# A change to a kernel

A Trainium2 kernel in raw Bass. Each change is traced through the code before it is run; then its result is given, and at the end why.

## The inputs

The reference program's inputs, by name, type and shape:

~~~text
dense_ctx: float32 [1024, 16]
ids: int32 [1024, 39]
tbl_0: float32 [12500, 16]
tbl_1: float32 [1250, 16]
tbl_2: float32 [125000, 16]
tbl_3: float32 [1250, 16]
tbl_4: float32 [1000, 16]
tbl_5: float32 [12500, 16]
tbl_6: float32 [12500, 16]
tbl_7: float32 [125000, 16]
tbl_8: float32 [1000, 16]
tbl_9: float32 [12500, 16]
tbl_10: float32 [1000, 16]
tbl_11: float32 [125000, 16]
tbl_12: float32 [1250, 16]
tbl_13: float32 [1250, 16]
tbl_14: float32 [1250, 16]
tbl_15: float32 [1000, 16]
tbl_16: float32 [12500, 16]
tbl_17: float32 [1250, 16]
tbl_18: float32 [12500, 16]
tbl_19: float32 [125000, 16]
tbl_20: float32 [12500, 16]
tbl_21: float32 [1250, 16]
tbl_22: float32 [125000, 16]
tbl_23: float32 [1000, 16]
tbl_24: float32 [1000, 16]
tbl_25: float32 [1250, 16]
tbl_26: float32 [1000, 16]
tbl_27: float32 [125000, 16]
tbl_28: float32 [125000, 16]
tbl_29: float32 [1250, 16]
tbl_30: float32 [1250, 16]
tbl_31: float32 [1000, 16]
tbl_32: float32 [125000, 16]
tbl_33: float32 [125000, 16]
tbl_34: float32 [1250, 16]
tbl_35: float32 [1000, 16]
tbl_36: float32 [1250, 16]
tbl_37: float32 [1000, 16]
tbl_38: float32 [125000, 16]
W_top1: float32 [400, 512]
b_top1: float32 [512]
W_top2: float32 [512, 256]
b_top2: float32 [256]
W_top3: float32 [256, 1]
L0_rec_W0: float32 [128, 1521]
L0_rec_b0: float32 [128]
L0_rec_W1: float32 [128, 4992]
L0_rec_b1: float32 [128]
L0_rec_W2: float32 [128, 4992]
L0_rec_b2: float32 [128]
~~~

## The kernel

This version passes the check below.

~~~python
from contextlib import ExitStack
import concourse.bass as bass
from concourse import mybir
F32 = mybir.dt.float32
F32R = mybir.dt.float32r
I32 = mybir.dt.int32
ALU = mybir.AluOpType
ACT = mybir.ActivationFunctionType
AX = mybir.AxisListType
P = 128
BATCH, F, D, H = 1024, 39, 16, 128
TB = P // D
TILES = P // TB
GT = 4
GROUPS = TILES // GT
BLOCKS = BATCH // P
SHIFTS = 21
SPC = 3
CH = SHIFTS // SPC
KC = SPC * F
XW = F + SHIFTS - 1
XBW = XW + F + 1
FP = F + 1
JB = 4
FILLS = -(-F // JB)
YB = 4
ACT_FILLS = (0, 2, 4, 5, 7, 9)
DVE_FILLS = (1, 3, 6, 8)
NADD = 12
PART_A, PART_B = 2 * NADD, 2 * NADD + 1
A0, A1 = PART_B + 1, PART_B + 9
BIAS = F + 2
SLOTS = F + 3
L1D, L2D = 512, 256
HALF = 512
GATHER_TILES = 12
def slot(j):
    return j if j < PART_A else j + 2
def view(base, dims):
    return bass.AP(tensor=base.tensor, offset=base.offset, ap=[list(base.ap[0])] + dims)
def tr_index(g, k):
    return 9 * g + k + (4 if g == GROUPS - 1 else 0)
TR_ROWS = 9 * (GROUPS - 1)
TR_BLOCK = 9 * GROUPS + 4
def tr(B, n):
    return B * TR_BLOCK + (n + 1 + TR_BLOCK - TR_ROWS)
def tr_before(B, n, by):
    return B * TR_BLOCK + (n + 1 + TR_BLOCK - TR_ROWS - by)
def group(B, g):
    return B * GROUPS + (g + 2)
def pairs(B, g, u):
    return B * TILES + (GT * g + u + 5)
def tile(B, t):
    return B * TILES + (t + 2)
def fill(B, t, i):
    return B * (TILES * FILLS) + (t * FILLS + i + 1)
def used(B, t, fills, i):
    return B * (TILES * len(fills)) + ((t + 1) * len(fills) + fills.index(i) + 1)
def program(nc, a, out):
    with ExitStack() as ctx:
        def sb(name, shape, dt=F32):
            return ctx.enter_context(nc.sbuf_tensor(name, shape, dt))
        def psum(name, shape):
            return ctx.enter_context(nc.psum_tensor(name, shape, F32))
        def sem(name):
            return ctx.enter_context(nc.semaphore(name))
        ident = sb("ident", [P, P])
        mask = sb("mask", [P, TB])
        w0 = sb("w0", [KC, CH, H])
        w1hi = sb("w1hi", [P, F * H], F32R)
        w1lo = sb("w1lo", [P, F * H], F32R)
        w2 = sb("w2", [P, F, H])
        wt1 = sb("wt1", [P, 3, L1D])
        wt1d = sb("wt1d", [D, L1D])
        wt2 = sb("wt2", [P, L1D // P, L2D])
        wt3 = sb("wt3", [P, L2D // P])
        biases = sb("biases", [P, 2])
        biases_d = sb("biases_d", [P, 2])
        bt1 = sb("bt1", [P, L1D // P])
        bt2 = sb("bt2", [P, L2D // P])
        ids = sb("ids", [P, BLOCKS + 1, F], I32)
        ids_now = sb("ids_now", [P, F], I32)
        rows = sb("rows", [P, F, D])
        x0t = sb("x0t", [P, P, D])
        x0 = sb("x0", [P, 2, GT, XBW])
        pair = sb("pair", [P, 2, SHIFTS * F])
        pair_t = sb("pair_t", [KC, CH, GT * P])
        x1hi = sb("x1hi", [P, 2, GT * P], F32R)
        x1lo = sb("x1lo", [P, 2, GT * P], F32R)
        prod = sb("prod", [P, 2, SLOTS, H])
        x2 = sb("x2", [P, 2, H])
        diag = sb("diag", [P, 2, TB, FP])
        G = sb("G", [P, FP, P])
        z1 = sb("z1", [P, BATCH + GT * TB])
        z2 = sb("z2", [P, BATCH + P])
        z3 = sb("z3", [P, BATCH + P])
        dense = sb("dense", [D, BATCH])
        w1raw = prod[:, 0, 0:F, :].rearrange("p j h -> p (j h)")
        w0b = pair_t[:, :, 0:H]
        h1 = prod[:, 0, 0:L1D // P * BATCH // H, :].rearrange("p (m a) h -> p m (a h)", m=L1D // P)
        h2 = prod[:, 1, 0:L2D // P * BATCH // H, :].rearrange("p (m a) h -> p m (a h)", m=L2D // P)
        yrow = x0t[0:1, 0:BATCH // D, :].rearrange("p b d -> p (b d)")
        Y = psum("Y", [P, YB, 512])
        TR = psum("TR", [P, 2, 512])
        X1P = psum("X1P", [P, 512])
        GZ = psum("GZ", [P, 512])
        GP = GZ[:, 0:TB * FP]
        ZP = GZ[:, 384:512]
        ids_in = sem("ids_in")
        consts_in = sem("consts_in")
        w0_in = sem("w0_in")
        w1_in = sem("w1_in")
        rest_in = sem("rest_in")
        stored = sem("stored")
        gathered = sem("gathered")
        ids_copied = sem("ids_copied")
        w0_ready = sem("w0_ready")
        w1hi_ready = sem("w1hi_ready")
        w1lo_ready = sem("w1lo_ready")
        bias_ready = sem("bias_ready")
        ones_ready = sem("ones_ready")
        x0t_zeroed = sem("x0t_zeroed")
        G_zeroed = sem("G_zeroed")
        tr_full = sem("tr_full")
        tr_copied = sem("tr_copied")
        pairs_ready = sem("pairs_ready")
        x1_full = sem("x1_full")
        x1hi_ready = sem("x1hi_ready")
        x1lo_ready = sem("x1lo_ready")
        y_full = sem("y_full")
        y_act = sem("y_act")
        y_dve = sem("y_dve")
        added = sem("added")
        part_ready = sem("part_ready")
        x2_ready = sem("x2_ready")
        diag_ready = sem("diag_ready")
        g_full = sem("g_full")
        g_copied = sem("g_copied")
        z2_copied = sem("z2_copied")
        z3_full = sem("z3_full")
        z3_copied = sem("z3_copied")
        z1_done = sem("z1_done")
        h1_full = sem("h1_full")
        h1_ready = sem("h1_ready")
        h2_full = sem("h2_full")
        h2_ready = sem("h2_ready")
        y_row_full = sem("y_row_full")
        y_row = sem("y_row")
        block = ctx.enter_context(nc.Block())
        @block.sync
        def _(sp):
            sp.dma_start(ids[:, :, :], a["ids"]).then_inc(ids_in, 16)
            sp.dma_start(w1raw, a["w1"]).then_inc(w1_in, 16)
            sp.dma_start(ident[:, :], a["ident"]).then_inc(consts_in, 16)
            sp.dma_start(mask[:, :], a["mask"]).then_inc(consts_in, 16)
            sp.dma_start(biases[:, :], a["biases"]).then_inc(consts_in, 16)
            sp.dma_start(w0[:, :, :], a["w0a"]).then_inc(w0_in, 16)
            sp.dma_start(w0b, a["w0b"]).then_inc(w0_in, 16)
            for q in range(2):
                sp.dma_start(prod[:, q, BIAS, :], a["b1"].to_broadcast([P, H])).then_inc(rest_in, 16)
            sp.dma_start(w2[:, :, :], a["w2"]).then_inc(rest_in, 16)
            sp.dma_start(wt1[:, :, :], a["wt1"]).then_inc(rest_in, 16)
            sp.dma_start(wt1d[:, :], a["wt1d"]).then_inc(rest_in, 16)
            sp.dma_start(wt2[:, :, :], a["wt2"]).then_inc(rest_in, 16)
            sp.dma_start(wt3[:, :], a["wt3"]).then_inc(rest_in, 16)
            sp.dma_start(bt1[:, :], a["bt1"]).then_inc(rest_in, 16)
            sp.dma_start(bt2[:, :], a["bt2"]).then_inc(rest_in, 16)
            sp.dma_start(dense[:, :], a["dense"]).then_inc(rest_in, 16)
            sp.wait_ge(y_row, 2)
            sp.dma_start(out.rearrange("b o -> o b"), yrow).then_inc(stored, 16)
            sp.wait_ge(stored, 16)
        REST = 10 * 16
        @block.gpsimd
        def _(pool):
            def gather(f):
                pool.indirect_dma_start(
                    out=rows[:, f, :], out_offset=None, in_=a[f"tbl_{f}"],
                    in_offset=bass.IndirectOffsetOnAxis(ap=ids_now[:, f:f + 1], axis=0),
                ).then_inc(gathered, 16)
            def next_ids(B):
                pool.tensor_copy(ids_now[:, :], ids[:, bass.ds(B + 1, 1), :].rearrange("p o f -> p (o f)")
                                 ).then_inc(ids_copied, 1)
            pool.memset(x0t[:, :, :], 0.0).then_inc(x0t_zeroed, 1)
            pool.wait_ge(ids_in, 16)
            pool.tensor_copy(ids_now[:, :], ids[:, 0, :]).then_inc(ids_copied, 1)
            pool.wait_ge(ids_copied, 1)
            for f in range(F):
                gather(f)
            pool.memset(x0[:, :, :, XBW - 1:XBW], 1.0).then_inc(ones_ready, 1)
            pool.memset(prod[:, 1, 0:BIAS, :], 0.0).then_inc(added, 1)
            pool.memset(G[:, :, :], 0.0).then_inc(G_zeroed, 1)
            pool.memset(diag[:, 1, :, :], 0.0).then_inc(diag_ready, 1)
            pool.wait_ge(consts_in, 48)
            pool.wait_ge(ones_ready, 1)
            with pool.Fori(0, BLOCKS) as B:
                for t in range(TILES):
                    g, u, q = t // GT, t % GT, t % 2
                    if u == 0:
                        pool.wait_ge(tr_copied, tr(B, tr_index(g - 1, 0)) if g else tr(B - 1, tr_index(GROUPS - 1, 0)))
                    pool.wait_ge(g_full, B * TILES + t)
                    if t == 1:
                        pool.wait_ge(ids_copied, B + 2)
                    xs = x0[:, g % 2, u, XW:XBW]
                    pool.tensor_tensor(diag[:, q, :, :], view(xs, [[0, TB], [1, FP]]),
                                       view(mask[:, :], [[1, TB], [0, FP]]), ALU.mult).then_inc(diag_ready, 1)
                    if t == 0:
                        pool.wait_ge(gathered, (B + 1) * (16 * F))
                        pool.wait_ge(tr_full, tr(B - 1, TR_ROWS + 3))
                        next_ids(B)
                    if 0 < t < GATHER_TILES:
                        for f in range(F * (t - 1) // (GATHER_TILES - 1), F * t // (GATHER_TILES - 1)):
                            gather(f)
                    pool.wait_ge(y_act, used(B, t, ACT_FILLS, 5))
                    pool.wait_ge(y_dve, used(B, t, DVE_FILLS, 3))
                    pool.tensor_tensor(prod[:, q, NADD:2 * NADD, :], prod[:, q, 0:NADD, :],
                                       prod[:, q, NADD:2 * NADD, :], ALU.add).then_inc(added, 1)
            pool.wait_ge(gathered, (BLOCKS + 1) * (16 * F))
        @block.tensor
        def _(pe):
            def rows_ready(B, q):
                if q == 0:
                    pe.wait_ge(gathered, (B + 2) * (16 * F))
                if not (isinstance(B, int) and q < 2):
                    pe.wait_ge(tr_copied, tr_before(B, TR_ROWS + q, 2))
            def turn_rows(B, q):
                n = TR_ROWS + q
                for e in range(4):
                    mm = pe.transpose(TR[0:F, n % 2, P * e:P * e + P], rows[:, :, 4 * q + e], ident[:, :])
                mm.then_inc(tr_full, 1)
            def turn_x0(B, g):
                n = tr_index(g, 0)
                if g == GROUPS - 1:
                    pe.wait_ge(tr_copied, tr(B, TR_ROWS + 3))
                else:
                    pe.wait_ge(tr_copied, tr_before(B, n, 2))
                lo = (g + 1) % GROUPS * GT
                for u in range(GT):
                    mm = pe.transpose(TR[:, n % 2, P * u:P * u + P],
                                      x0t[:, (lo + u) * TB:(lo + u + 1) * TB, :].rearrange("f b d -> f (b d)"),
                                      ident[:, :])
                mm.then_inc(tr_full, 1)
            def turn_pairs(B, g, u):
                pe.wait_ge(pairs_ready, pairs(B, g, u))
                for half, chunks in enumerate((range(0, 4), range(4, CH))):
                    n = tr_index(g, 1 + 2 * u + half)
                    pe.wait_ge(tr_copied, tr_before(B, n, 2))
                    for c in chunks:
                        mm = pe.transpose(TR[0:KC, n % 2, P * (c - chunks[0]):P * (c - chunks[0]) + P],
                                          pair[:, u % 2, KC * c:KC * c + KC], ident[:, :])
                    mm.then_inc(tr_full, 1)
            def cin1(B, g, c):
                if c == 0:
                    pe.wait_ge(tr_copied, tr(B, tr_index(g, 2 * GT)))
                    pe.wait_ge(x1lo_ready, B * (2 * GROUPS) + (2 * (g + 1)))
                mm = pe.matmul(X1P[:, :], w0[:, c, :], pair_t[:, c, :], start=(c == 0), stop=(c == CH - 1))
                if c == CH - 1:
                    mm.then_inc(x1_full, 1)
            def cin2(B, t, i):
                g, u = t // GT, t % GT
                if u == 0 and i == 0:
                    pe.wait_ge(x1hi_ready, group(B, g - 1))
                    pe.wait_ge(x1lo_ready, B * (2 * GROUPS) + (2 * g + 1))
                tb, ib = (t, i - YB) if i >= YB else (t - 1, i - YB + FILLS)
                if ib in ACT_FILLS:
                    pe.wait_ge(y_act, used(B, tb, ACT_FILLS, ib))
                else:
                    pe.wait_ge(y_dve, used(B, tb, DVE_FILLS, ib))
                lo, hi = JB * H * i, min(JB * H * (i + 1), F * H)
                y = Y[:, (t * FILLS + i) % YB, 0:hi - lo]
                xh = x1hi[:, g % 2, P * u:P * u + P]
                xl = x1lo[:, g % 2, P * u:P * u + P]
                pe.matmul(y, xh, w1hi[:, lo:hi], start=True, stop=False)
                pe.matmul(y, xh, w1lo[:, lo:hi], start=False, stop=False)
                if t == (GROUPS - 1) * GT and i < 4:
                    rows_ready(B, i)
                pe.matmul(y, xl, w1hi[:, lo:hi], start=False, stop=True).then_inc(y_full, 1)
            def cin3_g(B, t):
                pe.wait_ge(x2_ready, tile(B, t))
                pe.wait_ge(diag_ready, tile(B, t))
                pe.wait_ge(g_copied, B * TILES + (t + 1))
                pe.matmul(GP, x2[:, t % 2, :], diag[:, t % 2, :, :].rearrange("p b j -> p (b j)"),
                          start=True, stop=True).then_inc(g_full, 1)
            def cin3_z(B, j):
                if j == 0:
                    pe.wait_ge(g_copied, B * TILES + 1)
                mm = pe.matmul(ZP, w2[:, j, :], G[:, j, :], start=(j == 0), stop=(j == F - 1))
                if j == F - 1:
                    mm.then_inc(z3_full, 1)
            pe.wait_ge(consts_in, 48)
            for q in range(4):
                rows_ready(-1, q)
                turn_rows(-1, q)
            turn_x0(-1, GROUPS - 1)
            for u in range(GT):
                turn_pairs(-1, GROUPS - 1, u)
            pe.wait_ge(w0_ready, 1)
            for c in range(CH):
                cin1(-1, GROUPS - 1, c)
            pe.wait_ge(w1hi_ready, 1)
            pe.wait_ge(w1lo_ready, 1)
            pe.wait_ge(rest_in, REST)
            pe.wait_ge(G_zeroed, 1)
            with pe.Fori(0, BLOCKS) as B:
                for t in range(TILES):
                    g, u = t // GT, t % GT
                    for i in range(FILLS):
                        cin2(B, t, i)
                        if u == 0:
                            if g == GROUPS - 1 and i < 4:
                                turn_rows(B, i)
                            if i == 6:
                                turn_x0(B, g)
                        if u == 1 and i == 6:
                            turn_pairs(B, g, 0)
                        if u == 2 and i in (0, 4, 8):
                            turn_pairs(B, g, 1 + i // 4)
                        if u == 3 and 1 <= i <= CH:
                            cin1(B, g, i - 1)
                        if t == 1 and i < 8:
                            for j in range(5 * i, min(5 * i + 5, F)):
                                cin3_z(B, j)
                        if i == 8:
                            if t == 1:
                                pe.wait_ge(z3_copied, B + 1)
                            cin3_g(B, t - 1)
            cin3_g(BLOCKS, -1)
            for j in range(F):
                cin3_z(BLOCKS, j)
            pe.wait_ge(z1_done, 1)
            for n in range(BATCH // HALF):
                s = HALF * n
                for m in range(L1D // P):
                    if n:
                        pe.wait_ge(h1_ready, L1D // P * (n - 1) + m + 1)
                    w = slice(P * m, P * m + P)
                    pe.matmul(Y[:, m, :], wt1d[:, w], dense[:, s:s + HALF], start=True, stop=False)
                    pe.matmul(Y[:, m, :], wt1[:, 0, w], z1[:, s:s + HALF], start=False, stop=False)
                    if n == 0 and m == 0:
                        pe.wait_ge(z2_copied, BLOCKS + 1)
                    pe.matmul(Y[:, m, :], wt1[:, 1, w], z2[:, P + s:P + s + HALF], start=False, stop=False)
                    if n == 0 and m == 0:
                        pe.wait_ge(z3_copied, BLOCKS + 1)
                    pe.matmul(Y[:, m, :], wt1[:, 2, w], z3[:, P + s:P + s + HALF], start=False,
                              stop=True).then_inc(h1_full, 1)
            for n in range(BATCH // HALF):
                s = HALF * n
                pe.wait_ge(h1_ready, L1D // P * (n + 1))
                for m in range(L2D // P):
                    if n:
                        pe.wait_ge(h2_ready, m + 1)
                    for k in range(L1D // P):
                        mm = pe.matmul(TR[:, m, :], wt2[:, k, P * m:P * m + P], h1[:, k, s:s + HALF],
                                       start=(k == 0), stop=(k == L1D // P - 1))
                    mm.then_inc(h2_full, 1)
            for n in range(BATCH // HALF):
                pe.wait_ge(h2_ready, L2D // P * (n + 1))
                for k in range(L2D // P):
                    mm = pe.matmul([X1P, GZ][n][0:1, :], wt3[:, k:k + 1], h2[:, k, HALF * n:HALF * (n + 1)],
                                   start=(k == 0), stop=(k == L2D // P - 1))
                mm.then_inc(y_row_full, 1)
        @block.scalar
        def _(act):
            def rows_out(B, q):
                n = TR_ROWS + q
                act.wait_ge(tr_full, tr(B, n))
                act.activation(x0t[0:F, :, 4 * q:4 * q + 4].rearrange("f b e -> f e b"),
                               TR[0:F, n % 2, :].rearrange("f (e b) -> f e b", e=4), ACT.Copy).then_inc(tr_copied, 1)
            def x0_out(B, g):
                n = tr_index(g, 0)
                act.wait_ge(tr_full, tr(B, n))
                if not isinstance(B, int):
                    act.wait_ge(diag_ready, tile(B, GT * g - 1))
                    act.wait_ge(y_dve, used(B, GT * g - 1, DVE_FILLS, DVE_FILLS[-1]))
                src = TR[:, n % 2, :].rearrange("p (u f) -> p u f", u=GT)[:, :, 0:F]
                dst = x0[:, (g + 1) % 2, :, :]
                act.activation(dst[:, :, 0:F], src, ACT.Copy)
                act.activation(dst[:, :, F:XW], src[:, :, 0:XW - F], ACT.Copy)
                act.activation(dst[:, :, XW:XW + F], src, ACT.Copy).then_inc(tr_copied, 1)
            def pairs_out(B, g, u):
                if u == 0 and not isinstance(B, int):
                    act.wait_ge(x1_full, B * GROUPS + (g + 1))
                for half, (c, d) in enumerate(((0, 4), (4, CH))):
                    n = tr_index(g, 1 + 2 * u + half)
                    act.wait_ge(tr_full, tr(B, n))
                    act.activation(pair_t[:, c:d, P * u:P * u + P],
                                   TR[0:KC, n % 2, 0:P * (d - c)].rearrange("p (c n) -> p c n", n=P),
                                   ACT.Copy).then_inc(tr_copied, 1)
            def x1_out(B, g):
                act.wait_ge(x1_full, group(B, g))
                act.activation(x1hi[:, (g + 1) % 2, :], X1P[:, :], ACT.Identity,
                               bias=biases[:, 0:1]).then_inc(x1hi_ready, 1)
            def multiply(B, t, i):
                g, u = t // GT, t % GT
                act.wait_ge(y_full, fill(B, t, i))
                for j in range(JB * i, min(JB * (i + 1), F)):
                    k = j - JB * i
                    ins = act.activation(prod[:, t % 2, slot(j), :], Y[:, (t * FILLS + i) % YB, H * k:H * k + H],
                                         ACT.Copy, scale=x0[:, g % 2, u, j:j + 1])
                ins.then_inc(y_act, 1)
            def g_out(B, t):
                act.wait_ge(g_full, tile(B, t))
                b = t % TILES * TB
                act.activation(G[:, :, b:b + TB].rearrange("k j b -> k b j"),
                               GP.rearrange("k (b j) -> k b j", b=TB), ACT.Copy).then_inc(g_copied, 1)
            def z2_out(B):
                act.wait_ge(g_copied, B * TILES + 1)
                act.activation(z2[:, bass.ds(B * P, P)], G[:, F, :], ACT.Copy).then_inc(z2_copied, 1)
            def z3_out(B):
                act.wait_ge(z3_full, B + 1)
                act.activation(z3[:, bass.ds(B * P, P)], ZP, ACT.Identity,
                               bias=biases_d[:, 1:2]).then_inc(z3_copied, 1)
            act.wait_ge(w1_in, 16)
            act.activation(w1hi[:, :], w1raw, ACT.Copy).then_inc(w1hi_ready, 1)
            act.wait_ge(consts_in, 48)
            act.activation(biases_d[:, :], biases[:, :], ACT.Copy, scale=float(D)).then_inc(bias_ready, 1)
            act.wait_ge(bias_ready, 1)
            act.wait_ge(x0t_zeroed, 1)
            for q in range(4):
                rows_out(-1, q)
            x0_out(-1, GROUPS - 1)
            act.wait_ge(w0_ready, 1)
            for u in range(GT):
                pairs_out(-1, GROUPS - 1, u)
            x1_out(-1, GROUPS - 1)
            act.wait_ge(w1lo_ready, 1)
            act.wait_ge(G_zeroed, 1)
            act.sem_inc(y_act, len(ACT_FILLS))
            with act.Fori(0, BLOCKS) as B:
                for t in range(TILES):
                    g, u = t // GT, t % GT
                    if u == 0:
                        act.wait_ge(tr_copied, tr(B, tr_index(g - 1, 0)) if g else tr(B - 1, tr_index(GROUPS - 1, 0)))
                    act.wait_ge(x2_ready, B * TILES + t)
                    multiply(B, t, 0)
                    if t == 1:
                        z2_out(B)
                    if t == (GROUPS - 1) * GT:
                        rows_out(B, 0)
                        rows_out(B, 1)
                    if u == 3:
                        pairs_out(B, g, 3)
                    multiply(B, t, 2)
                    if t == (GROUPS - 1) * GT:
                        rows_out(B, 2)
                        rows_out(B, 3)
                    if u == 2:
                        pairs_out(B, g, 1)
                    multiply(B, t, 4)
                    multiply(B, t, 5)
                    if u == 2:
                        pairs_out(B, g, 2)
                    multiply(B, t, 7)
                    if u == 0:
                        x0_out(B, g)
                    if u == 1:
                        pairs_out(B, g, 0)
                    if t == 1:
                        z3_out(B)
                    if u == 3:
                        x1_out(B, g)
                    multiply(B, t, 9)
                    g_out(B, t - 1)
            g_out(BLOCKS, -1)
            z2_out(BLOCKS)
            act.wait_ge(x1lo_ready, 2 * (BLOCKS * GROUPS + 1))
            act.activation(z1[:, 0:BATCH], z1[:, 0:BATCH], ACT.Identity, bias=biases_d[:, 0:1]).then_inc(z1_done, 1)
            z3_out(BLOCKS)
            act.wait_ge(rest_in, REST)
            for n in range(BATCH // HALF):
                for m in range(L1D // P):
                    act.wait_ge(h1_full, L1D // P * n + m + 1)
                    act.activation(h1[:, m, HALF * n:HALF * (n + 1)], Y[:, m, :], ACT.Relu,
                                   bias=bt1[:, m:m + 1]).then_inc(h1_ready, 1)
            for n in range(BATCH // HALF):
                for m in range(L2D // P):
                    act.wait_ge(h2_full, L2D // P * n + m + 1)
                    act.activation(h2[:, m, HALF * n:HALF * (n + 1)], TR[:, m, :], ACT.Relu,
                                   bias=bt2[:, m:m + 1]).then_inc(h2_ready, 1)
            for n in range(BATCH // HALF):
                act.wait_ge(y_row_full, n + 1)
                act.activation(yrow[:, HALF * n:HALF * (n + 1)], [X1P, GZ][n][0:1, :],
                               ACT.Copy).then_inc(y_row, 1)
        @block.vector
        def _(dve):
            def make_pairs(B, g, u):
                if u == 0:
                    dve.wait_ge(tr_copied, tr(B, tr_index(g, 0)))
                if u >= 2:
                    dve.wait_ge(tr_full, tr(B, tr_index(g, 2 * u - 2)))
                elif not isinstance(B, int):
                    dve.wait_ge(tr_full, tr(B, tr_index(g - 1, 2 * u + 6)) if g
                                else tr(B - 1, tr_index(GROUPS - 1, 2 * u + 6)))
                xs = x0[:, (g + 1) % 2, u, 0:XW]
                dve.tensor_tensor(view(pair[:, u % 2, :], [[F, SHIFTS], [1, F]]), view(xs, [[0, SHIFTS], [1, F]]),
                                  view(xs, [[1, SHIFTS], [1, F]]), ALU.mult).then_inc(pairs_ready, 1)
            def x1_low(B, g):
                dve.wait_ge(x1hi_ready, group(B, g))
                dve.scalar_tensor_tensor(out=x1lo[:, (g + 1) % 2, :], in0=X1P[:, :], scalar=biases[:, 0:1],
                                         in1=x1hi[:, (g + 1) % 2, :].bitcast(F32), op0=ALU.add,
                                         op1=ALU.subtract).then_inc(x1lo_ready, 1)
            def z1_sum(B, g):
                dve.tensor_reduce(z1[:, bass.ds(B * P + GT * TB * (g + 1), GT * TB)],
                                  X1P[:, :].rearrange("p (b d) -> p b d", d=D), AX.X, ALU.add
                                  ).then_inc(x1lo_ready, 1)
            def multiply(B, t, i):
                g, u = t // GT, t % GT
                dve.wait_ge(y_full, fill(B, t, i))
                xs = x0[:, g % 2, u, JB * i:JB * i + JB]
                dve.tensor_tensor(prod[:, t % 2, slot(JB * i):slot(JB * i) + JB, :],
                                  Y[:, (t * FILLS + i) % YB, :].rearrange("p (j h) -> p j h", h=H),
                                  view(xs, [[1, JB], [0, H]]), ALU.mult).then_inc(y_dve, 1)
            def add_up(dst, q, lo, hi, ready):
                dve.tensor_reduce(dst, prod[:, q, lo:hi, :].rearrange("p j h -> p h j"), AX.X, ALU.add
                                  ).then_inc(ready, 1)
            def part_b(B, t):
                dve.wait_ge(y_act, used(B, t, ACT_FILLS, 9))
                dve.wait_ge(y_dve, used(B, t, DVE_FILLS, 8))
                add_up(prod[:, t % 2, PART_B, :], t % 2, A1, SLOTS, part_ready)
            def part_a(B, t):
                dve.wait_ge(y_act, used(B, t, ACT_FILLS, 7))
                dve.wait_ge(y_dve, used(B, t, DVE_FILLS, 6))
                add_up(prod[:, t % 2, PART_A, :], t % 2, A0, A1, part_ready)
            def total(B, t):
                dve.wait_ge(part_ready, B * (2 * TILES) + (2 * t + 3))
                dve.wait_ge(added, tile(B, t))
                if not (isinstance(B, int) and B < 0):
                    dve.wait_ge(g_full, B * TILES + (t + 1))
                add_up(x2[:, t % 2, :], t % 2, NADD, PART_B + 1, x2_ready)
            dve.wait_ge(w1_in, 16)
            dve.wait_ge(w1hi_ready, 1)
            dve.tensor_tensor(w1lo[:, :], w1raw, w1hi[:, :].bitcast(F32), ALU.subtract).then_inc(w1lo_ready, 1)
            dve.wait_ge(w0_in, 32)
            dve.tensor_tensor(w0[:, :, :], w0[:, :, :], w0b, ALU.add).then_inc(w0_ready, 1)
            for u in range(GT):
                make_pairs(-1, GROUPS - 1, u)
            dve.wait_ge(consts_in, 48)
            x1_low(-1, GROUPS - 1)
            z1_sum(-1, GROUPS - 1)
            dve.wait_ge(rest_in, REST)
            dve.wait_ge(added, 1)
            dve.wait_ge(w1lo_ready, 1)
            dve.sem_inc(y_dve, len(DVE_FILLS))
            with dve.Fori(0, BLOCKS) as B:
                for t in range(TILES):
                    g, u = t // GT, t % GT
                    multiply(B, t, 1)
                    part_b(B, t - 1)
                    multiply(B, t, 3)
                    total(B, t - 1)
                    if u == 1:
                        make_pairs(B, g, 0)
                    if u == 2:
                        make_pairs(B, g, 2)
                    multiply(B, t, 6)
                    if u == 2:
                        make_pairs(B, g, 3)
                    multiply(B, t, 8)
                    if u == 1:
                        make_pairs(B, g, 1)
                    if u == 3:
                        x1_low(B, g)
                        z1_sum(B, g)
                    part_a(B, t)
            part_b(BLOCKS, -1)
            total(BLOCKS, -1)
def _layout(inputs):
    import numpy as np
    ids = np.asarray(inputs["ids"])
    blocks = ids.reshape(BLOCKS, P, F).transpose(1, 0, 2)
    w0 = np.asarray(inputs["L0_rec_W0"]).reshape(H, F, F)
    w0a = np.zeros((SHIFTS, F, H), w0.dtype)
    w0b = np.zeros((SHIFTS, F, H), w0.dtype)
    j = np.arange(F)
    for s in range(SHIFTS - 1):
        k = (j + s) % F
        w0a[s] = w0[:, j, k].T
        if s:
            w0b[s] = w0[:, k, j].T
    def chunks(w):
        return w.reshape(CH, KC, H).transpose(1, 0, 2)
    wt1 = np.asarray(inputs["W_top1"])
    arrays = {
        "ids": np.concatenate([blocks, blocks[:, :1]], axis=1),
        "ident": np.eye(P, dtype=np.float32),
        "mask": np.repeat(np.eye(TB, dtype=np.float32), D, axis=0),
        "biases": np.stack([inputs["L0_rec_b0"], inputs["L0_rec_b2"]], axis=1),
        "b1": np.asarray(inputs["L0_rec_b1"]).reshape(1, H),
        "w0a": chunks(w0a),
        "w0b": chunks(w0b),
        "w1": np.asarray(inputs["L0_rec_W1"]).reshape(H, F, H).transpose(2, 1, 0).reshape(P, F * H),
        "w2": np.asarray(inputs["L0_rec_W2"]).reshape(H, F, H).transpose(2, 1, 0),
        "wt1": wt1[:3 * P].reshape(3, P, L1D).transpose(1, 0, 2),
        "wt1d": wt1[3 * P:],
        "wt2": np.asarray(inputs["W_top2"]).reshape(L1D // P, P, L2D).transpose(1, 0, 2),
        "wt3": np.asarray(inputs["W_top3"]).reshape(L2D // P, P).T,
        "bt1": np.asarray(inputs["b_top1"]).reshape(L1D // P, P).T,
        "bt2": np.asarray(inputs["b_top2"]).reshape(L2D // P, P).T,
        "dense": np.asarray(inputs["dense_ctx"]).T,
    }
    for f in range(F):
        arrays[f"tbl_{f}"] = np.asarray(inputs[f"tbl_{f}"])
    return {n: np.ascontiguousarray(v) for n, v in arrays.items()}
def kernel(**inputs):
    import concourse.bacc as _bacc
    from concourse.bass_utils import run_bass_kernel_spmd as _run
    nc = _bacc.Bacc("TRN2", target_bir_lowering=False, num_devices=1)
    arrays = _layout(inputs)
    aps = {n: nc.dram_tensor(f"in_{n}", v.shape, mybir.dt.from_np(v.dtype), kind="ExternalInput").ap()
           for n, v in arrays.items()}
    y = nc.dram_tensor("y_out", (BATCH, 1), F32, kind="ExternalOutput").ap()
    program(nc, aps, y)
    r = _run(nc, [{f"in_{n}": v for n, v in arrays.items()}], core_ids=[0])
    return r.results[0]["y_out"]
~~~

## The check

Each version is built for the chip and then run in the instruction-level simulator with its race detector on. The run must end, and the outputs must be finite and agree with the reference within bounds. A version can fail by a data race, a semaphore race, a deadlock, NaN or inf, wrong values, a read of memory that it has not written, or a refusal by the build. The simulator fills memory that was never written with NaN and refuses most reads of bytes that still belong to an earlier tile. The race detector takes semaphore waits and drains, with what follows from them, as order. Queue order serves between TensorE's matmuls and transposes, except in the row-tile case below; on another engine it does not order a compute instruction's write after an earlier compute instruction's read, whatever the distance. It also counts as data races, when nothing orders them, two engines on one PSUM bank and 32-partition quadrant, reads included; two matmuls from different row tiles of one tiling mode into one bank and quadrant; and two Pool instructions in which different Q7 cores both read or both write the same 16 partitions, the cores being counted from each operand's start partition. A wait on an engine's compute instruction covers its earlier compute instructions. Most reads of SBUF or PSUM bytes last written under another tensor's name are refused, padding included.

## Change 1, to the kernel above

~~~diff
--- before.py
+++ after.py
@@ -33,23 +33,31 @@
 SLOTS = F + 3
 L1D, L2D = 512, 256
 HALF = 512
+LEAD = 3
 GATHER_TILES = 12
 def slot(j):
     return j if j < PART_A else j + 2
 def view(base, dims):
     return bass.AP(tensor=base.tensor, offset=base.offset, ap=[list(base.ap[0])] + dims)
-def tr_index(g, k):
-    return 9 * g + k + (4 if g == GROUPS - 1 else 0)
-TR_ROWS = 9 * (GROUPS - 1)
-TR_BLOCK = 9 * GROUPS + 4
+TR_BLOCK = GROUPS + 2 * TILES + 4
+T_ROWS = TILES - GT
+def tr_rows(q):
+    return 2 * T_ROWS + T_ROWS // GT + q
+def tr_x0(t):
+    return 2 * t + t // GT + (4 if t >= T_ROWS else 0)
+def tr_pairs(t, half):
+    return 2 * t + t // GT + 1 + half + (4 if t >= T_ROWS else 0)
 def tr(B, n):
-    return B * TR_BLOCK + (n + 1 + TR_BLOCK - TR_ROWS)
+    return B * TR_BLOCK + (n + 1 + TR_BLOCK - tr_rows(0))
 def tr_before(B, n, by):
-    return B * TR_BLOCK + (n + 1 + TR_BLOCK - TR_ROWS - by)
-def group(B, g):
-    return B * GROUPS + (g + 2)
-def pairs(B, g, u):
-    return B * TILES + (GT * g + u + 5)
+    return B * TR_BLOCK + (n + 1 + TR_BLOCK - tr_rows(0) - by)
+def last_x0(B, t):
+    g = t // GT
+    return tr(B, tr_x0(GT * (g - 1))) if g else tr(B - 1, tr_x0(T_ROWS))
+def pairs(B, t):
+    return B * TILES + (t + 1)
+def x1(B, t):
+    return B * TILES + (t + 1)
 def tile(B, t):
     return B * TILES + (t + 2)
 def fill(B, t, i):
@@ -84,19 +92,19 @@
         x0t = sb("x0t", [P, P, D])
         x0 = sb("x0", [P, 2, GT, XBW])
         pair = sb("pair", [P, 2, SHIFTS * F])
-        pair_t = sb("pair_t", [KC, CH, GT * P])
-        x1hi = sb("x1hi", [P, 2, GT * P], F32R)
-        x1lo = sb("x1lo", [P, 2, GT * P], F32R)
+        pair_t = sb("pair_t", [KC, CH, P])
+        x1hi = sb("x1hi", [P, 2, P], F32R)
+        x1lo = sb("x1lo", [P, 2, P], F32R)
         prod = sb("prod", [P, 2, SLOTS, H])
         x2 = sb("x2", [P, 2, H])
         diag = sb("diag", [P, 2, TB, FP])
         G = sb("G", [P, FP, P])
-        z1 = sb("z1", [P, BATCH + GT * TB])
+        z1 = sb("z1", [P, BATCH + 2 * TB])
         z2 = sb("z2", [P, BATCH + P])
         z3 = sb("z3", [P, BATCH + P])
         dense = sb("dense", [D, BATCH])
         w1raw = prod[:, 0, 0:F, :].rearrange("p j h -> p (j h)")
-        w0b = pair_t[:, :, 0:H]
+        w0b = pair_t[:, :, :]
         h1 = prod[:, 0, 0:L1D // P * BATCH // H, :].rearrange("p (m a) h -> p m (a h)", m=L1D // P)
         h2 = prod[:, 1, 0:L2D // P * BATCH // H, :].rearrange("p (m a) h -> p m (a h)", m=L2D // P)
         yrow = x0t[0:1, 0:BATCH // D, :].rearrange("p b d -> p (b d)")
@@ -196,7 +204,7 @@
                 for t in range(TILES):
                     g, u, q = t // GT, t % GT, t % 2
                     if u == 0:
-                        pool.wait_ge(tr_copied, tr(B, tr_index(g - 1, 0)) if g else tr(B - 1, tr_index(GROUPS - 1, 0)))
+                        pool.wait_ge(tr_copied, last_x0(B, t))
                     pool.wait_ge(g_full, B * TILES + t)
                     if t == 1:
                         pool.wait_ge(ids_copied, B + 2)
@@ -205,7 +213,7 @@
                                        view(mask[:, :], [[1, TB], [0, FP]]), ALU.mult).then_inc(diag_ready, 1)
                     if t == 0:
                         pool.wait_ge(gathered, (B + 1) * (16 * F))
-                        pool.wait_ge(tr_full, tr(B - 1, TR_ROWS + 3))
+                        pool.wait_ge(tr_full, tr(B - 1, tr_rows(3)))
                         next_ids(B)
                     if 0 < t < GATHER_TILES:
                         for f in range(F * (t - 1) // (GATHER_TILES - 1), F * t // (GATHER_TILES - 1)):
@@ -221,45 +229,44 @@
                 if q == 0:
                     pe.wait_ge(gathered, (B + 2) * (16 * F))
                 if not (isinstance(B, int) and q < 2):
-                    pe.wait_ge(tr_copied, tr_before(B, TR_ROWS + q, 2))
+                    pe.wait_ge(tr_copied, tr_before(B, tr_rows(q), 2))
             def turn_rows(B, q):
-                n = TR_ROWS + q
+                n = tr_rows(q)
                 for e in range(4):
                     mm = pe.transpose(TR[0:F, n % 2, P * e:P * e + P], rows[:, :, 4 * q + e], ident[:, :])
                 mm.then_inc(tr_full, 1)
-            def turn_x0(B, g):
-                n = tr_index(g, 0)
-                if g == GROUPS - 1:
-                    pe.wait_ge(tr_copied, tr(B, TR_ROWS + 3))
+            def turn_x0(B, t):
+                n = tr_x0(t)
+                if t == T_ROWS:
+                    pe.wait_ge(tr_copied, tr(B, tr_rows(3)))
                 else:
                     pe.wait_ge(tr_copied, tr_before(B, n, 2))
-                lo = (g + 1) % GROUPS * GT
+                lo = (t + GT) % TILES
                 for u in range(GT):
                     mm = pe.transpose(TR[:, n % 2, P * u:P * u + P],
                                       x0t[:, (lo + u) * TB:(lo + u + 1) * TB, :].rearrange("f b d -> f (b d)"),
                                       ident[:, :])
-                mm.then_inc(tr_full, 1)
-            def turn_pairs(B, g, u):
-                pe.wait_ge(pairs_ready, pairs(B, g, u))
+                mm.then_inc(tr_full, 3 if isinstance(B, int) else 1)
+            def turn_pairs(B, t):
+                pe.wait_ge(pairs_ready, pairs(B, t + LEAD))
                 for half, chunks in enumerate((range(0, 4), range(4, CH))):
-                    n = tr_index(g, 1 + 2 * u + half)
+                    n = tr_pairs(t, half)
                     pe.wait_ge(tr_copied, tr_before(B, n, 2))
                     for c in chunks:
                         mm = pe.transpose(TR[0:KC, n % 2, P * (c - chunks[0]):P * (c - chunks[0]) + P],
-                                          pair[:, u % 2, KC * c:KC * c + KC], ident[:, :])
+                                          pair[:, (t + LEAD) % 2, KC * c:KC * c + KC], ident[:, :])
                     mm.then_inc(tr_full, 1)
-            def cin1(B, g, c):
+            def cin1(B, t, c):
                 if c == 0:
-                    pe.wait_ge(tr_copied, tr(B, tr_index(g, 2 * GT)))
-                    pe.wait_ge(x1lo_ready, B * (2 * GROUPS) + (2 * (g + 1)))
-                mm = pe.matmul(X1P[:, :], w0[:, c, :], pair_t[:, c, :], start=(c == 0), stop=(c == CH - 1))
+                    pe.wait_ge(tr_copied, tr(B, tr_pairs(t - 1, 1)) if t else tr(B - 1, tr_pairs(TILES - 1, 1)))
+                    pe.wait_ge(x1lo_ready, B * (2 * TILES) + (2 * (t + 2)))
+                mm = pe.matmul(X1P[:, 0:P], w0[:, c, :], pair_t[:, c, :], start=(c == 0), stop=(c == CH - 1))
                 if c == CH - 1:
                     mm.then_inc(x1_full, 1)
             def cin2(B, t, i):
-                g, u = t // GT, t % GT
-                if u == 0 and i == 0:
-                    pe.wait_ge(x1hi_ready, group(B, g - 1))
-                    pe.wait_ge(x1lo_ready, B * (2 * GROUPS) + (2 * g + 1))
+                if i == 0:
+                    pe.wait_ge(x1hi_ready, x1(B, t))
+                    pe.wait_ge(x1lo_ready, B * (2 * TILES) + (2 * t + 1))
                 tb, ib = (t, i - YB) if i >= YB else (t - 1, i - YB + FILLS)
                 if ib in ACT_FILLS:
                     pe.wait_ge(y_act, used(B, tb, ACT_FILLS, ib))
@@ -267,11 +274,11 @@
                     pe.wait_ge(y_dve, used(B, tb, DVE_FILLS, ib))
                 lo, hi = JB * H * i, min(JB * H * (i + 1), F * H)
                 y = Y[:, (t * FILLS + i) % YB, 0:hi - lo]
-                xh = x1hi[:, g % 2, P * u:P * u + P]
-                xl = x1lo[:, g % 2, P * u:P * u + P]
+                xh = x1hi[:, t % 2, :]
+                xl = x1lo[:, t % 2, :]
                 pe.matmul(y, xh, w1hi[:, lo:hi], start=True, stop=False)
                 pe.matmul(y, xh, w1lo[:, lo:hi], start=False, stop=False)
-                if t == (GROUPS - 1) * GT and i < 4:
+                if t == T_ROWS and i < 4:
                     rows_ready(B, i)
                 pe.matmul(y, xl, w1hi[:, lo:hi], start=False, stop=True).then_inc(y_full, 1)
             def cin3_g(B, t):
@@ -290,32 +297,27 @@
             for q in range(4):
                 rows_ready(-1, q)
                 turn_rows(-1, q)
-            turn_x0(-1, GROUPS - 1)
-            for u in range(GT):
-                turn_pairs(-1, GROUPS - 1, u)
+            turn_x0(-1, T_ROWS)
+            turn_pairs(-1, TILES - 3)
             pe.wait_ge(w0_ready, 1)
-            for c in range(CH):
-                cin1(-1, GROUPS - 1, c)
+            for t in range(TILES - 2, TILES):
+                for c in range(CH):
+                    cin1(-1, t, c)
+                turn_pairs(-1, t)
             pe.wait_ge(w1hi_ready, 1)
             pe.wait_ge(w1lo_ready, 1)
             pe.wait_ge(rest_in, REST)
             pe.wait_ge(G_zeroed, 1)
             with pe.Fori(0, BLOCKS) as B:
                 for t in range(TILES):
-                    g, u = t // GT, t % GT
                     for i in range(FILLS):
                         cin2(B, t, i)
-                        if u == 0:
-                            if g == GROUPS - 1 and i < 4:
-                                turn_rows(B, i)
-                            if i == 6:
-                                turn_x0(B, g)
-                        if u == 1 and i == 6:
-                            turn_pairs(B, g, 0)
-                        if u == 2 and i in (0, 4, 8):
-                            turn_pairs(B, g, 1 + i // 4)
-                        if u == 3 and 1 <= i <= CH:
-                            cin1(B, g, i - 1)
+                        if t == T_ROWS and i < 4:
+                            turn_rows(B, i)
+                        if t % GT == 0 and i == 6:
+                            turn_x0(B, t)
+                        if i >= 3:
+                            cin1(B, t, i - 3)
                         if t == 1 and i < 8:
                             for j in range(5 * i, min(5 * i + 5, F)):
                                 cin3_z(B, j)
@@ -323,6 +325,7 @@
                             if t == 1:
                                 pe.wait_ge(z3_copied, B + 1)
                             cin3_g(B, t - 1)
+                    turn_pairs(B, t)
             cin3_g(BLOCKS, -1)
             for j in range(F):
                 cin3_z(BLOCKS, j)
@@ -361,33 +364,33 @@
         @block.scalar
         def _(act):
             def rows_out(B, q):
-                n = TR_ROWS + q
+                n = tr_rows(q)
                 act.wait_ge(tr_full, tr(B, n))
                 act.activation(x0t[0:F, :, 4 * q:4 * q + 4].rearrange("f b e -> f e b"),
                                TR[0:F, n % 2, :].rearrange("f (e b) -> f e b", e=4), ACT.Copy).then_inc(tr_copied, 1)
-            def x0_out(B, g):
-                n = tr_index(g, 0)
+            def x0_out(B, t):
+                n = tr_x0(t)
                 act.wait_ge(tr_full, tr(B, n))
                 if not isinstance(B, int):
-                    act.wait_ge(diag_ready, tile(B, GT * g - 1))
-                    act.wait_ge(y_dve, used(B, GT * g - 1, DVE_FILLS, DVE_FILLS[-1]))
+                    act.wait_ge(diag_ready, tile(B, t - 1))
+                    act.wait_ge(y_dve, used(B, t - 1, DVE_FILLS, DVE_FILLS[-1]))
                 src = TR[:, n % 2, :].rearrange("p (u f) -> p u f", u=GT)[:, :, 0:F]
-                dst = x0[:, (g + 1) % 2, :, :]
+                dst = x0[:, (t // GT + 1) % 2, :, :]
                 act.activation(dst[:, :, 0:F], src, ACT.Copy)
                 act.activation(dst[:, :, F:XW], src[:, :, 0:XW - F], ACT.Copy)
-                act.activation(dst[:, :, XW:XW + F], src, ACT.Copy).then_inc(tr_copied, 1)
-            def pairs_out(B, g, u):
-                if u == 0 and not isinstance(B, int):
-                    act.wait_ge(x1_full, B * GROUPS + (g + 1))
+                act.activation(dst[:, :, XW:XW + F], src, ACT.Copy).then_inc(
+                    tr_copied, 3 if isinstance(B, int) else 1)
+            def pairs_out(B, t):
+                act.wait_ge(x1_full, B * TILES + (t + LEAD))
                 for half, (c, d) in enumerate(((0, 4), (4, CH))):
-                    n = tr_index(g, 1 + 2 * u + half)
+                    n = tr_pairs(t, half)
                     act.wait_ge(tr_full, tr(B, n))
-                    act.activation(pair_t[:, c:d, P * u:P * u + P],
+                    act.activation(pair_t[:, c:d, :],
                                    TR[0:KC, n % 2, 0:P * (d - c)].rearrange("p (c n) -> p c n", n=P),
                                    ACT.Copy).then_inc(tr_copied, 1)
-            def x1_out(B, g):
-                act.wait_ge(x1_full, group(B, g))
-                act.activation(x1hi[:, (g + 1) % 2, :], X1P[:, :], ACT.Identity,
+            def x1_out(B, t):
+                act.wait_ge(x1_full, x1(B, t))
+                act.activation(x1hi[:, t % 2, :], X1P[:, 0:P], ACT.Identity,
                                bias=biases[:, 0:1]).then_inc(x1hi_ready, 1)
             def multiply(B, t, i):
                 g, u = t // GT, t % GT
@@ -417,52 +420,43 @@
             act.wait_ge(x0t_zeroed, 1)
             for q in range(4):
                 rows_out(-1, q)
-            x0_out(-1, GROUPS - 1)
+            x0_out(-1, T_ROWS)
             act.wait_ge(w0_ready, 1)
-            for u in range(GT):
-                pairs_out(-1, GROUPS - 1, u)
-            x1_out(-1, GROUPS - 1)
+            pairs_out(-1, TILES - 3)
+            x1_out(-1, TILES)
+            pairs_out(-1, TILES - 2)
             act.wait_ge(w1lo_ready, 1)
             act.wait_ge(G_zeroed, 1)
             act.sem_inc(y_act, len(ACT_FILLS))
             with act.Fori(0, BLOCKS) as B:
                 for t in range(TILES):
-                    g, u = t // GT, t % GT
-                    if u == 0:
-                        act.wait_ge(tr_copied, tr(B, tr_index(g - 1, 0)) if g else tr(B - 1, tr_index(GROUPS - 1, 0)))
+                    if t % GT == 0:
+                        act.wait_ge(tr_copied, last_x0(B, t))
                     act.wait_ge(x2_ready, B * TILES + t)
                     multiply(B, t, 0)
+                    x1_out(B, t + 1)
+                    pairs_out(B - 1, TILES - 1) if t == 0 else pairs_out(B, t - 1)
                     if t == 1:
                         z2_out(B)
-                    if t == (GROUPS - 1) * GT:
+                    if t == T_ROWS:
                         rows_out(B, 0)
                         rows_out(B, 1)
-                    if u == 3:
-                        pairs_out(B, g, 3)
                     multiply(B, t, 2)
-                    if t == (GROUPS - 1) * GT:
+                    if t == T_ROWS:
                         rows_out(B, 2)
                         rows_out(B, 3)
-                    if u == 2:
-                        pairs_out(B, g, 1)
                     multiply(B, t, 4)
                     multiply(B, t, 5)
-                    if u == 2:
-                        pairs_out(B, g, 2)
                     multiply(B, t, 7)
-                    if u == 0:
-                        x0_out(B, g)
-                    if u == 1:
-                        pairs_out(B, g, 0)
+                    if t % GT == 0:
+                        x0_out(B, t)
                     if t == 1:
                         z3_out(B)
-                    if u == 3:
-                        x1_out(B, g)
                     multiply(B, t, 9)
                     g_out(B, t - 1)
             g_out(BLOCKS, -1)
             z2_out(BLOCKS)
-            act.wait_ge(x1lo_ready, 2 * (BLOCKS * GROUPS + 1))
+            act.wait_ge(x1lo_ready, 2 * (BLOCKS * TILES + 1))
             act.activation(z1[:, 0:BATCH], z1[:, 0:BATCH], ACT.Identity, bias=biases_d[:, 0:1]).then_inc(z1_done, 1)
             z3_out(BLOCKS)
             act.wait_ge(rest_in, REST)
@@ -482,25 +476,26 @@
                                ACT.Copy).then_inc(y_row, 1)
         @block.vector
         def _(dve):
-            def make_pairs(B, g, u):
-                if u == 0:
-                    dve.wait_ge(tr_copied, tr(B, tr_index(g, 0)))
-                if u >= 2:
-                    dve.wait_ge(tr_full, tr(B, tr_index(g, 2 * u - 2)))
-                elif not isinstance(B, int):
-                    dve.wait_ge(tr_full, tr(B, tr_index(g - 1, 2 * u + 6)) if g
-                                else tr(B - 1, tr_index(GROUPS - 1, 2 * u + 6)))
-                xs = x0[:, (g + 1) % 2, u, 0:XW]
-                dve.tensor_tensor(view(pair[:, u % 2, :], [[F, SHIFTS], [1, F]]), view(xs, [[0, SHIFTS], [1, F]]),
+            def make_pairs(B, t):
+                if isinstance(B, int):
+                    dve.wait_ge(tr_copied, tr(B, tr_x0(T_ROWS)))
+                    if t == TILES + 2:
+                        dve.wait_ge(tr_full, tr(B, tr_pairs(TILES - 3, 1)))
+                else:
+                    dve.wait_ge(tr_copied, last_x0(B, t) if t < TILES else tr(B, tr_x0(T_ROWS)))
+                    p = t - 2 - LEAD
+                    dve.wait_ge(tr_full, tr(B, tr_pairs(p, 1)) if p >= 0 else tr(B - 1, tr_pairs(p + TILES, 1)))
+                xs = x0[:, t // GT % 2, t % GT, 0:XW]
+                dve.tensor_tensor(view(pair[:, t % 2, :], [[F, SHIFTS], [1, F]]), view(xs, [[0, SHIFTS], [1, F]]),
                                   view(xs, [[1, SHIFTS], [1, F]]), ALU.mult).then_inc(pairs_ready, 1)
-            def x1_low(B, g):
-                dve.wait_ge(x1hi_ready, group(B, g))
-                dve.scalar_tensor_tensor(out=x1lo[:, (g + 1) % 2, :], in0=X1P[:, :], scalar=biases[:, 0:1],
-                                         in1=x1hi[:, (g + 1) % 2, :].bitcast(F32), op0=ALU.add,
+            def x1_low(B, t):
+                dve.wait_ge(x1hi_ready, x1(B, t))
+                dve.scalar_tensor_tensor(out=x1lo[:, t % 2, :], in0=X1P[:, 0:P], scalar=biases[:, 0:1],
+                                         in1=x1hi[:, t % 2, :].bitcast(F32), op0=ALU.add,
                                          op1=ALU.subtract).then_inc(x1lo_ready, 1)
-            def z1_sum(B, g):
-                dve.tensor_reduce(z1[:, bass.ds(B * P + GT * TB * (g + 1), GT * TB)],
-                                  X1P[:, :].rearrange("p (b d) -> p b d", d=D), AX.X, ALU.add
+            def z1_sum(B, t):
+                dve.tensor_reduce(z1[:, bass.ds(B * P + TB * t, TB)],
+                                  X1P[:, 0:P].rearrange("p (b d) -> p b d", d=D), AX.X, ALU.add
                                   ).then_inc(x1lo_ready, 1)
             def multiply(B, t, i):
                 g, u = t // GT, t % GT
@@ -531,35 +526,26 @@
             dve.tensor_tensor(w1lo[:, :], w1raw, w1hi[:, :].bitcast(F32), ALU.subtract).then_inc(w1lo_ready, 1)
             dve.wait_ge(w0_in, 32)
             dve.tensor_tensor(w0[:, :, :], w0[:, :, :], w0b, ALU.add).then_inc(w0_ready, 1)
-            for u in range(GT):
-                make_pairs(-1, GROUPS - 1, u)
+            for t in range(TILES, TILES + LEAD):
+                make_pairs(-1, t)
             dve.wait_ge(consts_in, 48)
-            x1_low(-1, GROUPS - 1)
-            z1_sum(-1, GROUPS - 1)
+            x1_low(-1, TILES)
+            z1_sum(-1, TILES)
             dve.wait_ge(rest_in, REST)
             dve.wait_ge(added, 1)
             dve.wait_ge(w1lo_ready, 1)
             dve.sem_inc(y_dve, len(DVE_FILLS))
             with dve.Fori(0, BLOCKS) as B:
                 for t in range(TILES):
-                    g, u = t // GT, t % GT
                     multiply(B, t, 1)
+                    x1_low(B, t + 1)
+                    z1_sum(B, t + 1)
                     part_b(B, t - 1)
                     multiply(B, t, 3)
                     total(B, t - 1)
-                    if u == 1:
-                        make_pairs(B, g, 0)
-                    if u == 2:
-                        make_pairs(B, g, 2)
                     multiply(B, t, 6)
-                    if u == 2:
-                        make_pairs(B, g, 3)
+                    make_pairs(B, t + LEAD)
                     multiply(B, t, 8)
-                    if u == 1:
-                        make_pairs(B, g, 1)
-                    if u == 3:
-                        x1_low(B, g)
-                        z1_sum(B, g)
                     part_a(B, t)
             part_b(BLOCKS, -1)
             total(BLOCKS, -1)
~~~

### Trace

1. Diff hunks in order.
- Constants: `LEAD = 3`. `TR_BLOCK` and the `tr_*` index helpers are rewritten, `pairs` now takes a tile index, and `x1` is a per-tile count.
- Buffers: `pair_t`, `x1hi`, `x1lo` shrink to one tile of 128 columns. `z1` gets 16 spare columns, and `w0b` is all of `pair_t`.
- Pool: only its `tr_copied` and `tr_full` arguments change.
- PE: `turn_x0`, `turn_pairs`, `cin1`, `cin2` go per tile. `X1P[:, 0:P]` is used, the prologue makes tiles 0 and 1, and `turn_pairs(B, t)` ends each tile.
- Act: `x0_out`, `pairs_out`, `x1_out` go per tile. `x1_out(B, t + 1)` and `pairs_out` of tile t-1 follow `multiply(B, t, 0)`.
- DVE: `make_pairs`, `x1_low`, `z1_sum` go per tile.

2. Transpose numbering. `TR_BLOCK` = 4 + 32 + 4 = 40 and `T_ROWS` = 12. `tr_x0` gives 0, 9, 18, 31 for t = 0, 4, 8, 12. `tr_pairs` gives 1,2 for t=0, 7,8 for t=3, 10,11 for t=4, 25,26 for t=11, 32,33 for t=12 and 38,39 for t=15. `tr_rows` gives 27 to 30. All 40 values appear once, and `tr(B, n)` = 40B + n + 14.

3. Prologue counts. Is the increment of 3 consistent? Rows give 1 to 4. `turn_x0(-1, 12)` raises `tr_full` to 7, while its own target is tr(-1,31) = 5; the two extra stand for the omitted pairs 32, 33. `turn_pairs(-1, 13)` then reaches 8, 9, which are tr(-1,34) and tr(-1,35). Tiles 14 and 15 give 10 to 13, and tr(0,0) = 14 follows. `tr_copied` gets the same 3 from `x0_out`. On the increment's legality, the Trainium skill says compute semaphores increment by 1, without saying that a larger amount on an engine instruction is refused; this is left as a small doubt.

4. Prologue order. `turn_pairs(-1, 13)` needs `pairs_ready` ≥ 1, from `make_pairs(-1, 16)`, whose slot 0 matches (13+3)%2 = 0. `make_pairs(-1, 18)` reuses slot 0 after `tr_full` ≥ 9, that is after the second half of pairs 13. `cin1(-1, 14, 0)` needs `tr_copied` ≥ 9 and `x1lo_ready` ≥ 0. `pairs_out(-1, 14)` needs `x1_full` ≥ 1 before it overwrites `pair_t`. `cin1(-1, 15, 0)` needs `tr_copied` ≥ 11 and `x1lo_ready` ≥ 2, from `x1_low(-1, 16)` and `z1_sum(-1, 16)`. It all runs through, and `pairs_out(-1, 15)` is left to Act's loop at t=0.

5. `w0b` over `pair_t`: Act writes `pair_t` only after `act.wait_ge(w0_ready, 1)`, so the add that reads it is done. Closed.

6. X1P and x1 slots in the loop. At tile t, `cin1` makes tile t+2 from pairs turned by `turn_pairs(B, t-1)`. It waits `x1lo_ready` ≥ 32B + 2(t+2), which is `z1_sum` of tile t+1, so X1P is free. `x1_out(B, t + 1)` writes slot (t+1)%2, last read by cin2 of tile t-1. It follows `act.wait_ge(y_full, fill(B, t, 0))`, and a wait on PE's later matmul covers those reads. `x1_low` sits behind `fill(B, t, 1)` in the same way. No race here.

7. `pair` slots and x0. `make_pairs(B, t')` waits for `turn_pairs` of t'-5, the last reader of slot t'%2. For t'=4 it waits for tr(0,0) = 14, from `x0_out(0, 0)`. The DVE reads of x0's old half precede multiply 8 of tile 4g-1, on which `x0_out` waits through `y_dve`. For Act's own reads, PE's wait on `y_act` precedes `turn_x0`, and `tr_full` carries that back. Closed.

8. `z1`: the largest start is 7·128 + 8·16 = 1024, ending at 1032, within 1040. Closed.

9. An ordinary tile for a cycle, t=1. PE's `cin2(0, 1, 0)` needs x1 of tile 1, made by Act and DVE during tile 0. Act then passes `multiply(0, 1, 0)`, `x1_out(0, 2)` and `pairs_out(0, 0)`, whose transposes ended PE's tile 0. The first PE wait on those copies is `cin1(0, 1, 0)` at i=3, after fill 0's `y_full`. Progress is made.

10. Tile 12, where rows are turned. Does PE demand a copy before releasing fill 0? In `cin2`, the lines
`if t == T_ROWS and i < 4:` / `rows_ready(B, i)`
stand before the third matmul, which alone carries `.then_inc(y_full, 1)`. For B=0, `rows_ready(0, 0)` executes `pe.wait_ge(tr_copied, tr_before(B, tr_rows(q), 2))` = 27 + 14 - 2 = 39. Its exemption for q < 2 needs an integer B, and the loop's B is not one.

11. Who brings `tr_copied` to 39? tr(0,25) = 39, and 25 is `tr_pairs(11, 0)`, copied by `pairs_out(0, 11)`. After Act's tile 11, the last copy is `pairs_out(0, 10)`, with n = 23 and 24, count 38. Only Act increments `tr_copied`, and step 3 shows no surplus. In tile 12 Act reaches `pairs_out(B, t - 1)` after `multiply(B, t, 0)`.

12. `multiply(0, 12, 0)` begins with `act.wait_ge(y_full, fill(B, t, i))`, fill = 12·10 + 0 + 1 = 121. PE has made 120 increments by the end of tile 11, and the 121st is behind the wait of step 10. So PE waits for Act's copy 39, while Act waits for PE's fill 121. In the earlier code n=25, 26 were the pairs of u=3, copied by `pairs_out(B, g, 3)` inside tile 11, so the same wait was already met. The new placement after `multiply(B, t, 0)` moves that copy across the tile boundary.

13. Could another engine free it? Pool's gathers for the next block are issued by t=11 and do not touch `tr_copied`. DVE stops at `multiply(0, 12, 1)`, needing `y_full` ≥ 122. Nothing else increments either semaphore.

14. Weighing. The cycle of steps 10 to 12 holds on every schedule in the first block, at tile 12. The accesses traced in steps 4 to 8 are ordered before that point. The increment of 3 in step 3 is the only lesser doubt, as a possible refusal. The forecast is a hang with PE at `tr_copied` ≥ 39 and Act at `y_full` ≥ 121.

Verdict before the run: it deadlocks (chance of passing: 3 in 100).

### Result

The version deadlocked.

~~~text
DeadlockException: Deadlock detected!
simulate(): machine quiescent with 20 timeline(s) still parked — deadlock:
  core 0 I-1870: parked on SemWait { wait: SyncWait { sync_type: semaphore, id: 116, ant_name: Some("tr_copied"), wait_mode: sem_ge_reg, wait_value: None, wait_reg: Some("PE_tmp_1867") }, receive_overhead_ns: 29 }
  core 0 I-3179: parked on SemWait { wait: SyncWait { sync_type: semaphore, id: 121, ant_name: Some("y_full"), wait_mode: sem_ge_reg, wait_value: None, wait_reg: Some("Activation_tmp_3176") }, receive_overhead_ns: 8 }
[cut]
~~~

## Trying a fix

Steps 10 to 12 already found this fault. I-1870, `tr_copied` through `PE_tmp_1867`, is PE's wait for 39; I-3179, `y_full` through `Activation_tmp_3176`, is Act's wait for 121. The printed wait values are None, so the counts rest on the trace.

~~~diff
--- before.py
+++ after.py
@@ -434,7 +434,7 @@
                         act.wait_ge(tr_copied, last_x0(B, t))
                     act.wait_ge(x2_ready, B * TILES + t)
+                    pairs_out(B - 1, TILES - 1) if t == 0 else pairs_out(B, t - 1)
                     multiply(B, t, 0)
                     x1_out(B, t + 1)
-                    pairs_out(B - 1, TILES - 1) if t == 0 else pairs_out(B, t - 1)
                     if t == 1:
                         z2_out(B)
~~~

Pair copies now precede Act's wait for fill 0, so 39 and 40 arrive without tile 12's `y_full`. Their inputs, `tr_full` from `turn_pairs(B, t - 1)` and `x1_full` at 16B + t + 2, come from PE's previous tile, so no new cycle is seen. Guards on `TR` and `pair_t` stay explicit, and no count changes. The remaining risk is a later race or deadlock that the stop in tile 12 hid, which seems small. Chance of passing: 90 in 100.

The patched version passed the check.

The run confirms that the patch cures the cycle, in the simulator; the patched version was not run on a chip. It adds no cross-engine wait, since PE issues those transposes before fill 0 anyway. It puts the pair copies ahead of fill 0 and `x1_out` in every tile, although tile 12 alone needed the new order. Another place is PE: `rows_ready(B, i)` could stand after each fill's third matmul, before `turn_rows` (not run).

## Why change 1 failed

The rule is the code's own semaphore counts: a wait can end only if the increments it counts do not themselves depend on something that the waiting engine signals after the wait.

A chip would hang too: the Trainium skill names an unsatisfiable set of semaphore waits as a cause of hangs, and matmuls start in program order (not run).

The trace in hindsight. The forecast of a hang was right, and steps 10 to 12 decided it; they hold when recounted. Step 1 is loose where it says that `turn_x0` and `x0_out` go per tile: they take a tile index now, but still run once per group of four tiles, and the forecast does not rest on this. Step 3's doubt about an increment of 3 is settled for the build and simulator only, since the patched version keeps it and passes; a chip was not run. No fault showed in the orderings that steps 4 to 8 closed: the patched version passes with their waits unchanged, and only the place of `pairs_out` in Act's tile moved.

To carry over. When a change moves a semaphore increment to a later place in its engine's program order, recheck each wait that counts it, and ask whether the producer must first receive something that the waiting engine signals after that wait.
